# A change to a kernel

A Trainium2 kernel in raw Bass. Each change is traced through the code before it is run; then its result is given, and at the end why.

## The inputs

From the reference program:

~~~python
kernel_name = 'mk_gnn_preln_d2_gnn_r8_20d13c'
~~~

The reference program's inputs, by name, type and shape:

~~~text
x: float32 [1250, 512]
src: int32 [20000]
dst: int32 [20000]
L0_gnn_norm1_g: float32 [512]
L0_gnn_norm1_b: float32 [512]
L0_gnn_norm2_g: float32 [512]
L0_gnn_norm2_b: float32 [512]
L0_gnn_W_conv: float32 [512, 512]
L0_gnn_b_conv: float32 [512]
L0_gnn_Wq: float32 [512, 512]
L0_gnn_Wk: float32 [512, 512]
L0_gnn_Wv: float32 [512, 512]
L0_gnn_Wo: float32 [512, 512]
L0_gnn_proj: float32 [256, 64]
L1_gnn_eps: float32 []
L1_gnn_W1: float32 [512, 1024]
L1_gnn_b1: float32 [1024]
L1_gnn_g1: float32 [1024]
L1_gnn_be1: float32 [1024]
L1_gnn_W2: float32 [1024, 512]
L1_gnn_b2: float32 [512]
L1_gnn_g2: float32 [512]
L1_gnn_be2: float32 [512]
~~~

## The kernel

This version passes the check below. Parts that the changes do not touch are left out, as marked.

~~~python
from contextlib import ExitStack
import concourse.bass as bass
from concourse import mybir
F32 = mybir.dt.float32
F32R = mybir.dt.float32r
F16 = mybir.dt.float16
F8 = mybir.dt.float8e4
I32 = mybir.dt.int32
U8 = mybir.dt.uint8
ALU = mybir.AluOpType
ACT = mybir.ActivationFunctionType
AX = mybir.AxisListType
P = 128
KIB = 1024
N, D, HID, E = 1250, 512, 1024, 20000
# ... lines 16 to 18 left out
T = 10
L = N // T
FB = D // P
# ... lines 22 to 43 left out
Y_OF = [next(j for j, (a, b) in enumerate(Y_TILES) if a <= i < b) for i in range(T)]
# ... lines 45 to 50 left out
NPAR = sum(n for _, n in PARAMS)
PAR0 = {}
for _n, _k in PARAMS:
    PAR0[_n] = sum(k for _, k in PARAMS[:len(PAR0)])
# ... lines 55 to 69 left out
LAST_COLS = {"A32": (850, 300), "A33": (1150, 100)}
END_COLS = [(0, 500), (500, 500), (1000, 250)]
def u_cols(f):
    return END_COLS if f == FB - 1 else COLS
def unit_cols(name):
# ... lines 75 to 81 stand in the diff
    "", "G1 G3 G5 G7 G9 A00 A20 A01 A21", "K0 N1 D1 TA0", "K1 F1 TA1", "PT Q1 WO0", "Q0 N0 WO1",
    "hT0 hT2 hT4 hT6 hT8 P MX0 MX1 MX2 MX3 KV0 KV1 KV2 KV3 O0 O1 O2 O3",
    "hT1 hT3 hT5 hT7 hT9 FR V0 V1 G0 G2 G4 G6 G8 D0 A10 D2 A30 A11"))
    for name in names.split()}
LAST_BANKS = (6, 4, 0, 1, 2, 3, 7, 5)
assert len(LAST_BANKS) == len(LAST)
def plan_banks():
    place, used = {}, [0] * 8
    def take(name, bank):
        place[name] = (bank, used[bank])
        used[bank] += 1
    for slot in SLOTS:
        for name in slot:
            if name in PAIR_BANKS:
                for bank in PAIR_BANKS[name]:
                    take(f"{name}.{bank % 2}", bank)
            elif name in LONE_BANKS:
                take(name, LONE_BANKS[name])
            if name == "K0":
                take("firsts", 7)
                take("chosen1", 5)
                take("chosen0", 4)
    for name, bank in zip(LAST, LAST_BANKS):
        take(name, bank)
    for n, (f, c) in enumerate(A1_FIRST):
        take(f"B{f}{c}", n)
    take("x0", 6)
    take("x1", 7)
    for i in range(T):
        if i >= 2:
            take(f"x{i}", 6)
        take(f"g{i}", 7)
    take("B20", 6)
    for n, (f, c) in enumerate(A1_REST[1:]):
        take(f"B{f}{c}", n)
    n = 5
    for b in range(HB):
        for c in range(NC):
            take(f"Z{b}{c}", n % 8)
            n += 1
    n = 0
    for f in range(FB):
        for c in range(NC):
            take(f"U{f}{c}", n % 6)
            n += 1
        for j in range(len(OUT_TILES) if f < FB - 1 else 0):
            take(f"out{f}{j}", 6 + (3 * f + j) % 2)
    for j, bank in enumerate(END_BANKS):
        take(f"out{FB - 1}{j}", bank)
# ... lines 131 to 140 left out
PLACE = plan_banks()
class Own:
    def __init__(self, eng, sem):
        self.eng, self.sem, self.n = eng, sem, 0
    def mark(self, ins):
        self.n += 1
        ins.then_inc(self.sem, 1)
        return self.n
    def after(self, n):
        self.eng.wait_ge(self.sem, n)
    def step(self, ins):
        self.after(self.mark(ins))
def gnn_kernel(nc, x, src, dst, params, eps, w_conv, wq, wk, wv, wo, proj, w1, w2, out):
    with ExitStack() as ctx:
        sems = {}
        def sem(name):
            if name not in sems:
                sems[name] = ctx.enter_context(nc.semaphore(name))
            return sems[name]
        def place(name, shape, dt, kib):
            pad = nc.sbuf_tensor(name + "_at", [P, int(kib * KIB)], U8)
            pad.__enter__()
            it = nc.sbuf_tensor(name, shape, dt)
            t = it.__enter__()
            it.__exit__(None, None, None)
            pad.__exit__(None, None, None)
            return t
# ... lines 168 to 174 left out
        ident = place("ident", [P, P], F32, 4.5)
# ... lines 176 to 184 left out
        sqr = place("sqr", [P, FB, D], F32, 100)
# ... lines 186 to 190 left out
        granule = place("granule", [P, GPR], F16, 6.6875)
        irregular = place("irregular", [1, 1], I32, 6.90625)
        neg_bc = place("neg_bc", [P, FB], F32, 6.9375)
        falls = place("falls", [L, 1], F16, 7)
# ... lines 195 to 201 stand in the diff
        mv_row = place("mv_row", [L, T, 2], F32, 86.90625)
        bn_tmp = place("bn_tmp", [P, 2, HB], F32, 87)
        bn_s = place("bn_s", [P, HB], F32, 87.09375)
        bn_t = place("bn_t", [P, HB], F32, 87.125)
        ln_tmp = place("ln_tmp", [L, 2, T], F32, 87.15625)
        var_eps = place("var_eps", [P, HB], F32, 7.65625)
        ln_s = place("ln_s", [L, T], F32, 87.25)
        ln_b = place("ln_b", [L, T], F32, 87.3125)
# ... lines 210 to 219 left out
        hh = place("hh", [L, T, D], F16, 45)
        hl = place("hl", [L, T, D], F16, 55)
        hT = place("hT", [P, FB, N], F32, 65)
        ring = place("ring", [P, 2, JOBS, CPL], F16, 112.75)
        S = place("S", [P, 2, JOBS, P], F16, 116.75)
# ... lines 225 to 228 left out
        edges_of = [place(f"edges_of{c}", [P, CHUNKS, w], F16, at) for c, ((_, w), at) in enumerate(zip(COLS, (125.75, 127.53125, 151)))]
# ... lines 230 to 248 left out
        def x_tile(i):
            return x_in[i // 2][:, i % 2, :]
# ... lines 251 to 270 left out
        x1 = place("x1", [L, T, D], F32, 154)
# ... lines 272 to 283 left out
        hring1 = place("hring1", [L, 3, D], F32, 146)
        first_rows = place("first_rows", [L, 2, D // 2], F32, 152)
# ... lines 286 to 290 left out
        banks = [ctx.enter_context(nc.psum_tensor(f"bank{i}", [P, 512], F32)) for i in range(8)]
        full = [sem(f"full{i}") for i in range(8)]
        free = [sem(f"free{i}") for i in range(8)]
        def open_group(eng, name):
            bank, turn = PLACE[name]
            if turn:
                eng.wait_ge(free[bank], turn)
            return banks[bank]
        def close_group(ins, name):
            ins.then_inc(full[PLACE[name][0]], 1)
        def read_group(eng, name):
            bank, turn = PLACE[name]
            eng.wait_ge(full[bank], turn + 1)
            return banks[bank]
        def free_group(ins, name):
            ins.then_inc(free[PLACE[name][0]], 1)
# ... lines 307 to 343 left out
        def _(sp):
            def key_weights(half):
                cols = slice(half * D // 2, (half + 1) * D // 2)
                sp.dma_start(wB[:, :, cols], w_t(wk)[:, :, cols]).then_inc(sem(f"d_wk{half}"), 16)
# ... lines 348 to 361 left out
            sp.dma_start(eps_col[:], eps.broadcast_to([P, 1])).then_inc(sem("d_par"), 16)
# ... lines 363 to 375 left out
            for half in range(2):
                sp.dma_start(w2_s[half][:], w_t(w2)[:, 4 * half:4 * half + 4, :]).then_inc(sem(f"d_w2{half}"), 16)
            sp.wait_ge(full[PLACE["WO1"][0]], PLACE["WO1"][1] + 1)
            sp.wait_ge(sem("s_w1l"), 2)
            for half in range(2):
                for r in ROWS:
                    sp.dma_start(x1[r, 5 * half:5 * half + 5, :], x_t[5 * half:5 * half + 5].rearrange("t l d -> l t d")[r])\
                      .then_inc(sem(f"d_x1{half}"), 16)
# ... lines 384 to 390 left out
        def _(pool):
# ... lines 392 to 418 left out
            def row_scales(i, n, done):
                s, b = ln_s[:, i:i + n], ln_b[:, i:i + n]
                own.step(pool.tensor_tensor(s, ln_tmp[:, 0, i:i + n], minus_half[0:L, 0:n], ALU.pow))
                pool.tensor_tensor(b, ln_tmp[:, 1, i:i + n], s, ALU.mult).then_inc(done, 1)
            def inverse_root(k, done):
                pool.tensor_tensor(bn_tmp[:, 1, k:k + 1], var_eps[:, k:k + 1], minus_half[:, 0:1], ALU.pow).then_inc(done, 1)
            def batch_scales(k, n, g, b, done):
                s, t = bn_s[:, k:k + n], bn_t[:, k:k + n]
                own.step(pool.tensor_tensor(bn_tmp[:, 1, k:k + n], var_eps[:, k:k + n], minus_half[:, 0:n], ALU.pow))
                own.step(pool.tensor_tensor(s, bn_tmp[:, 1, k:k + n], g, ALU.mult))
                own.step(pool.tensor_tensor(bn_tmp[:, 0, k:k + n], mv_f[:, k:k + n, 0], s, ALU.mult))
                pool.tensor_tensor(t, b, bn_tmp[:, 0, k:k + n], ALU.subtract).then_inc(done, 1)
# ... lines 431 to 434 left out
            own.step(pool.tensor_scalar(wcol[:, 1:2], wcol[:, 0:1], 1e-30, None, ALU.add))
# ... lines 436 to 439 left out
            factor = wscale[:, 0:1].broadcast_to([P, FB])
            pool.tensor_tensor(bn_0[:, 0, :], bn_s[:, 0:FB], factor, ALU.mult).then_inc(sem("s_bn0"), 1)
            pool.tensor_tensor(bn_0[:, 1, :], bn_t[:, 0:FB], factor, ALU.mult).then_inc(sem("s_bn0"), 1)
            def normed(i):
# ... lines 444 to 448 left out
                pool.wait_ge(free[PLACE[f"hT{i}"][0]], PLACE[f"hT{i}"][1] + 1)
                for f in range(FB):
                    ins = pool.tensor_scalar(hn[:, i % 2, f, :], hT[:, f, i * L:(i + 1) * L], s[:, f:f + 1], b[:, f:f + 1],
                                             ALU.mult, ALU.add)
# ... lines 453 to 456 left out
            for layer in range(2):
                pool.wait_ge(sem(f"s_mean_w{layer}"), 1)
                m, s = mean_w[layer], scale_w[layer]
                own.step(pool.tensor_scalar(m[:, 1:2], m[:, 0:1], 1e-30, None, ALU.add))
                pool.tensor_tensor(s[:, 0:1], m[:, 1:2], minus_half[:, 0:1], ALU.pow).then_inc(sem(f"s_scale_w{layer}"), 1)
            for f in range(FB - 1):
                pool.wait_ge(sem("s_mv2"), f + 1)
# ... lines 464 to 479 stand in the diff
                nonlocal n
                for f, ci in order:
                    c0, w = COLS[ci]
                    pool.wait_ge(sem("s_agh1"), n + 1)
                    pool.tensor_tensor(agg_lo[:, f, c0:c0 + w], aggf[:, n % 4, 0:w],
                                       agg_hi[:, f, c0:c0 + w], ALU.subtract)\
# ... lines 486 to 489 left out
            def low_z(b):
                pool.wait_ge(sem("s_ah"), b + 1)
                pool.tensor_tensor(a_lo[:, b, :], zr[:, b % 2, :], a_hi[:, b, :], ALU.subtract)\
# ... lines 493 to 504 left out
        def _(act):
# ... lines 506 to 511 left out
            def copy(o, i, scale=1.0):
                return act.activation(o, i, ACT.Copy, scale=scale)
            def rows_T(i):
                ps = read_group(act, f"hT{i}")
                free_group(copy(hT[:, :, i * L:(i + 1) * L],
                                ps[:, 0:FB * L].rearrange("p (f l) -> p f l", f=FB)), f"hT{i}")
            def rows(i):
                x_landed(act, i)
                act.wait_ge(sem("s_rs"), i + 1)
                act.activation(hring[:, i % HR, :], x_tile(i), ACT.Relu,
                               bias=ln_b[:, i:i + 1], scale=ln_s[:, i:i + 1]).then_inc(sem("s_h"), 1)
            SCALE = float(DH) ** -0.25
            def attention(name):
# ... lines 525 to 538 left out
                elif name in ("Q0", "Q1", "K0", "K1"):
                    a, f = "QK".index(name[0]), 2 * int(name[1])
                    ps = read_group(act, name)[:].rearrange("p (f n) -> p f n", f=2)
                    copy(tqk[:, a, f:f + 2, :], ps, SCALE).then_inc(sem("s_tqk"), 1)
                    free_group(act.activation(sq[:, a, f:f + 2, :], ps, ACT.Square, scale=SCALE), name)
                elif name[:2] == "MX":
# ... lines 545 to 555 left out
                    for j, h in enumerate(heads_of(name)):
                        act.wait_ge(sem("s_ek"), h + 1)
                        act.sem_inc(free[PLACE[f"UK{g}.{j}"][0]], 1)
                        act.activation(kf[:, h % 4], kf[:, h % 4], ACT.Identity, bias=keps[:, 0:1], scale=1.0 / 16)\
                           .then_inc(sem("s_kf"), 1)
                elif name[:2] == "UQ":
# ... lines 562 to 566 left out
                    for j, h in enumerate(heads_of(name)):
# ... lines 568 to 573 left out
                        act.sem_inc(free[PLACE[f"UQ{g}.{j}"][0]], 1)
# ... lines 575 to 598 left out
            def weight_squares(layer, half):
                raw_w, junk = ((w1_s, sq1), (w2_s, sq2))[layer]
                act.wait_ge(sem(f"d_w{layer + 1}{half}"), 16)
                if half:
                    act.wait_ge(sem(f"s_ssq_w{layer}"), half)
                act.activation(junk[:], raw_w[half][:], ACT.Square, accum_out=ssq_w[layer][:, half:half + 1])\
                   .then_inc(sem(f"s_ssq_w{layer}"), 1)
            def weight_mean(layer):
                name = f"F{layer + 1}"
                ps = read_group(act, name)
                copy(mean_w[layer][:, 0:1], ps[:, 0:1], 1.0 / (D * HID)).then_inc(sem(f"s_mean_w{layer}"), 1)
                act.wait_ge(sem(f"s_mean_w{layer}"), 1)
                act.sem_inc(free[PLACE[name][0]], 1)
# ... lines 612 to 616 left out
            def conv_high(i):
                ps = read_group(act, f"G{i}")
                copy(hh[:, i, :], ps[0:L, :]).then_inc(sem("s_gh"), 1)
# ... lines 620 to 645 left out
            for t in range(len(SLOTS)):
                for name in [n for n in SLOTS[t] if not late(n)] if t else ():
                    if name == "FR":
                        ps = read_group(act, name)
                        copy(wcol[:, 0:1], ps[:, 0:1], 1.0 / D).then_inc(sem("s_fr"), 1)
                        act.wait_ge(sem("s_fr"), 1)
                        act.sem_inc(free[PLACE[name][0]], 1)
# ... lines 653 to 666 left out
                if t < NW:
                    act.wait_ge(sem("s_win"), t + 1)
                    copy(at_of(AT, t), counts_of(t)).then_inc(sem("s_at"), 1)
# ... lines 670 to 682 left out
            for half in range(2):
                weight_squares(1, half)
            weight_mean(1)
            for half in range(2):
                weight_high(1, half)
            for f in range(FB):
                act.wait_ge(sem("s_bn2"), f + 1)
                for y0, y1 in ([(0, N)], [(0, N)], [(0, L), (L, N)], Y_PIECES[1:])[f]:
                    y = hT[:, f, y0:y1]
                    act.activation(y, y, ACT.Identity, bias=bn_t[:, f:f + 1], scale=bn_s[:, f:f + 1])\
                       .then_inc(sem("s_yna"), 1)
            def rows_T1(i):
                ps = read_group(act, f"g{i}")
                if i == 0:
                    act.wait_ge(sem("s_agg_terms"), 1)
                free_group(act.activation(hT[:, :, i * L:(i + 1) * L],
                                          ps[:, 0:FB * L].rearrange("p (f l) -> p f l", f=FB),
                                          ACT.Identity, scale=agg_terms[:, 3:4]), f"g{i}")
            ps = read_group(act, "x0")
            act.wait_ge(sem("s_x0_stats"), 1)
            copy(x1[:, 0, :], ps[0:L, :]).then_inc(sem("s_x0"), 1)
            act.wait_ge(sem("s_x0"), 1)
            act.sem_inc(free[PLACE["x0"][0]], 1)
            for i in range(T):
                act.wait_ge(sem("s_rsb"), i + 1)
                if i >= 3:
                    act.wait_ge(sem("s_x1h"), i - 2)
                    act.wait_ge(sem("s_hlb"), i - 2)
                    act.wait_ge(full[7], PLACE[f"g{i - 3}"][1] + 1)
# ... lines 712 to 724 stand in the diff
            n = 0
            def high_agg1(order):
                nonlocal n
                for f, ci in order:
                    c0, w = COLS[ci]
                    act.wait_ge(sem("s_agf1"), n + 1)
                    copy(agg_hi[:, f, c0:c0 + w], aggf[:, n % 4, 0:w]).then_inc(sem("s_agh1"), 1)
# ... lines 732 to 734 left out
            def z_out(b, ci):
# ... lines 736 to 738 left out
                ps = read_group(act, f"Z{b}{ci}")
# ... lines 740 to 743 left out
                free_group(ins, f"Z{b}{ci}")
# ... lines 745 to 757 left out
            def u_out(f, ci):
                c0, w = u_cols(f)[ci]
                ps = read_group(act, f"U{f}{ci}")
# ... lines 761 to 764 left out
                free_group(ins, f"U{f}{ci}")
            def u_norm(f):
# ... lines 767 to 769 left out
                if f == FB - 1:
                    for ci in range(NC):
                        bank, turn = PLACE[f"U{f}{ci}"]
                        act.wait_ge(free[bank], turn + 1)
                for j, (t0, t1) in enumerate(out_tiles(f)):
                    if f == FB - 1 and j in END_DVE:
                        continue
# ... lines 777 to 786 left out
            for n, j in enumerate(END_ORDER):
# ... lines 788 to 790 left out
        def _(dve):
            own = Own(dve, sem("own_dve"))
            dve.memset(edge[96:L, :, EROW:], PAD_DST).then_inc(sem("s_pad"), 1)
            def row_terms(i):
                dve.tensor_scalar(ln_tmp[:, 0, i:i + 1], mv_row[:, i, 1:2], LN_EPS, None, ALU.add)
# ... lines 796 to 803 stand in the diff
            dve.wait_ge(sem("d_dst"), 16 * len(EDGE_LOADS))
            own.step(dve.tensor_copy(keys[:], edge[:, 0, 0:EROW + GRAN:GRAN]))
            own.step(dve.memset(keys[0:1, 0:1], -1.0))
            dve.wait_ge(sem("s_from"), 1)
            own.step(dve.tensor_tensor(below[:], lane_from[0:L].unsqueeze(1).broadcast_to([L, GPR + 1, LANES]),
                                       keys[:].unsqueeze(2).broadcast_to([L, GPR + 1, LANES]), ALU.is_gt))
            dve.tensor_tensor(first[:, :, 0:LANES], below[:, 0:GPR, :], below[:, 1:, :], ALU.subtract)\
# ... lines 811 to 813 left out
            def irregular_flag():
                ps = read_group(dve, "firsts")
                own.mark(dve.memset(from_row[:, LANES:], float(EROW * L // GRAN - 1)))
                own.mark(dve.tensor_copy(from_row[:, 0:LANES], ps[0:1, 0:LANES]))
                own.step(dve.tensor_copy(n_falls[:], ps[0:1, P:P + 1]))
                dve.sem_inc(free[PLACE["firsts"][0]], 1)
                own.step(dve.tensor_tensor(span_row[:], from_row[:, 1:], from_row[:, 0:LANES], ALU.subtract))
                own.step(dve.tensor_reduce(longest[:, 0:1], span_row[:], AX.X, ALU.max))
                own.step(dve.tensor_scalar(longest[:, 1:2], longest[:, 0:1], float(REACH - 1), None, ALU.is_gt))
                own.step(dve.tensor_tensor(irregular[:], longest[:, 1:2], n_falls[:], ALU.add))
                dve.sem_inc(sem("s_flag"), 1)
            def twice(a):
                return a.unsqueeze(2).broadcast_to([P, CHUNKS * LANES, 2])
            ps = read_group(dve, "chosen1")[:, 0:CHUNKS * LANES]
            own.step(dve.tensor_scalar(tile16[:], ps, float(L // 2), 1.0 / L, ALU.subtract, ALU.mult))
            free_group(dve.scalar_tensor_tensor(lane2[:], twice(tile16[:]), float(-L), twice(ps), ALU.mult, ALU.add), "chosen1")
            ps = read_group(dve, "chosen0")[:, 0:CHUNKS * LANES]
            own.step(dve.scalar_tensor_tensor(code2[:], twice(ps), float(T), twice(tile16[:]), ALU.mult, ALU.add))
            dve.wait_ge(free[PLACE["chosen1"][0]], PLACE["chosen1"][1] + 1)
            def local_destinations():
                free_group(dve.tensor_scalar(dst2[:], twice(ps), float(TILE_BASE // T), None, ALU.add), "chosen0")
            def edges_of_destinations():
                dve.wait_ge(free[PLACE["chosen0"][0]], PLACE["chosen0"][1] + 1)
# ... lines 837 to 858 left out
            def attention(name):
                if name == "P":
                    ps = read_group(dve, name)
                    free_group(dve.tensor_copy(diag[:], ps[:, 0:32].rearrange("p (a n h) -> p a h n", a=2, n=2)), name)
                    dve.wait_ge(free[PLACE[name][0]], PLACE[name][1] + 1)
                elif name[:2] == "UK":
# ... lines 865 to 868 left out
                    dve.sem_inc(sem("s_kmax"), 1)
                elif name[:2] == "MX":
# ... lines 871 to 874 left out
                    dve.sem_inc(free[PLACE[name][0]], 1)
                    dve.scalar_tensor_tensor(nbk[:, 2 * g:2 * g + 2, :], diag[:, 1, 2 * g:2 * g + 2, :], -1.0,
                                             kmaxall[:, 2 * g:2 * g + 2].unsqueeze(2).broadcast_to([P, 2, 2]),
                                             ALU.mult, ALU.subtract).then_inc(sem("s_nbk"), 1)
                elif name[:2] == "UQ":
                    for j, h in enumerate(heads_of(name)):
                        ps = read_group(dve, f"{name}.{j}")
                        own.step(dve.tensor_reduce(qmax[:, h, :], ps[:].rearrange("p (n m) -> p n m", n=2), AX.X, ALU.max))
                        dve.scalar_tensor_tensor(nbq[:, h, :], diag[:, 0, h, :], -1.0, qmax[:, h, :],
                                                 ALU.mult, ALU.subtract).then_inc(sem("s_nbq"), 1)
# ... lines 885 to 895 left out
                elif name[:2] == "DX":
# ... lines 897 to 900 left out
                    with dve.If_lt(none_r, flag_r):
                        far.step(dve.tensor_scalar(d, ps, 1.0, wscale[:, 0:1], ALU.max, ALU.mult))
                        far.step(dve.reciprocal(d, d))
                        dve.sem_inc(free[PLACE[name][0]], 1)
                    with dve.Else():
                        dve.sem_inc(free[PLACE[name][0]], 1)
                    dve.end_ifs()
                elif name[0] == "D":
# ... lines 909 to 911 left out
                    dve.wait_ge(free[PLACE[name][0]], PLACE[name][1] + 1)
                    own.step(dve.tensor_scalar(d, d, 1.0, wscale[:, 0:1], ALU.max, ALU.mult))
                    n_deg[0] = own.mark(dve.reciprocal(d, d))
                elif name[:2] == "WO":
# ... lines 916 to 922 left out
                    dve.sem_inc(free[PLACE[name][0]], 1)
            n_deg = [0]
            def weight_low(layer, half):
                dve.wait_ge(sem(f"s_w{layer + 1}h"), half + 1)
# ... lines 927 to 929 left out
                dve.scalar_tensor_tensor(lo[:, ks, :], raw_w[half][:], scale_w[layer][:, 0:1], hi[:, ks, :],
                                         ALU.mult, ALU.subtract).then_inc(sem(f"s_w{layer + 1}l"), 1)
            def aggregate_terms():
# ... lines 933 to 939 left out
                dve.sem_inc(sem("s_agg_terms"), 1)
            def undo_terms():
# ... lines 942 to 947 left out
                dve.sem_inc(sem("s_undo"), 1)
            def feature_stats(f, ci, ap):
                return dve.bn_stats(st_f[:, f, ci, :], ap)
            def tile_stats(i):
# ... lines 952 to 955 left out
                for k in range(a, b):
                    dve.wait_ge(free[PLACE[f"hT{k}"][0]], PLACE[f"hT{k}"][1] + 1)
                for f in range(FB):
                    own.mark(dve.bn_stats(st_1[:, f, group, :], hT[:, f, a * L:b * L]))
            def normed_parts(i):
# ... lines 961 to 964 left out
                dve.tensor_tensor(hn_lo[:, i % 2], hn[:, i % 2], hn_hi[:, i % 2], ALU.subtract).then_inc(sem("s_hns"), 1)
# ... lines 966 to 969 left out
            made = dve.alloc_register("groups_made")
# ... lines 971 to 973 left out
            def low_counts(t):
# ... lines 975 to 978 left out
                with dve.Else():
                    dve.wait_ge(sem("s_win"), t + 1)
                    dve.sem_inc(sem(f"s_lo{t % 2}"), 1)
            far = Own(dve, sem("own_far"))
            def further_edges(t):
                with dve.If_lt(none_r, flag_r):
# ... lines 985 to 991 left out
                    with dve.Fori(0, EROW // FAR) as i:
                        dve.wait_ge(sem("s_grp"), dve.snap(made, min_val=1, max_val=1 << 20))
# ... lines 994 to 1006 left out
            def mean_rows(name):
# ... lines 1008 to 1014 left out
                if name in RAW:
                    dve.wait_ge(free[PLACE[name][0]], PLACE[name][1] + 1)
# ... lines 1017 to 1019 left out
                else:
                    ps = read_group(dve, name)
                    free_group(dve.tensor_tensor(tmp, ps[:, 0:w], rdb[:, c0:c0 + w], ALU.mult), name)
                    dve.wait_ge(free[PLACE[name][0]], PLACE[name][1] + 1)
# ... lines 1024 to 1056 left out
            for t in range(NW):
# ... lines 1058 to 1066 left out
                for name in SLOTS[t - 1] if t else ():
                    if name[:2] == "hT":
                        tile_stats(int(name[2]))
                        if name == f"hT{T - 1}":
                            own.after(own.n)
                            for f in range(FB):
                                own.mark(dve.bn_aggr(mv_f[:, f, :], st_1[:, f, 0:len(STAT_TILES)].rearrange("p c s -> p (c s)")))
                            own.after(own.n)
                            feature_terms(0, FB).then_inc(sem("s_mv1"), 1)
                if t == SPLIT_AT:
                    dve.wait_ge(sem("s_wch"), 1)
                    dve.scalar_tensor_tensor(wC_lo[:], wC[:], wscale[:, 0:1], wC_hi[:], ALU.mult, ALU.subtract)\
# ... lines 1079 to 1092 left out
            def last_scales(k, g, b, root, done, meanwhile=lambda: None):
                taken = own.mark(dve.scalar_tensor_tensor(bn_tmp[:, 0, k:k + 1], mv_f[:, k, 0:1], -1.0, g, ALU.mult, ALU.mult))
                meanwhile()
                dve.wait_ge(root, 1)
                own.mark(dve.tensor_tensor(bn_s[:, k:k + 1], bn_tmp[:, 1, k:k + 1], g, ALU.mult))
                own.after(taken)
                own.step(dve.scalar_tensor_tensor(bn_t[:, k:k + 1], bn_tmp[:, 1, k:k + 1], bn_tmp[:, 0, k:k + 1], b,
                                                  ALU.mult, ALU.add))
                dve.sem_inc(done, 1)
# ... lines 1102 to 1147 stand in the diff
                c0, w = COLS[ci]
                if k == 0:
                    dve.wait_ge(free[7], PLACE["g9"][1] + 1)
                ps = read_group(dve, f"B{f}{ci}")
                if k >= 4:
                    dve.wait_ge(sem("s_agl1"), k - 3)
                ins = dve.scalar_tensor_tensor(aggf[:, k % 4, 0:w], ps[:, 0:w], agg_terms[:, 1:2],
                                               hT[:, f, c0:c0 + w], ALU.mult, ALU.add).then_inc(sem("s_agf1"), 1)
                dve.wait_ge(sem("s_agf1"), k + 1)
                dve.sem_inc(free[PLACE[f"B{f}{ci}"][0]], 1)
            def z_stats(b, ci):
                c0, w = COLS[ci]
                bank, turn = PLACE[f"Z{b}{ci}"]
                dve.wait_ge(free[bank], turn + 1)
                own.mark(feature_stats(b, ci, zr[:, b % 2, c0:c0 + w]))
# ... lines 1163 to 1165 left out
            for b in range(HB):
# ... lines 1167 to 1173 left out
                own.after(own.n)
                own.step(feature_moments(b))
                feature_terms(b, 1).then_inc(sem("s_mvz"), 1)
            for ci, (c0, w) in enumerate(COLS):
# ... lines 1178 to 1180 left out
                dve.tensor_tensor(a_lo[:, HB - 1, c0:c0 + w], z, hi, ALU.subtract)\
                   .then_inc(sem("s_al_last"), 1)
            dve.wait_ge(sem("s_x1h"), T)
            def out_added(f, j):
                dve.sem_inc(free[PLACE[f"out{f}{j}"][0]], 1)
                dve.sem_inc(sem("s_out"), 1)
# ... lines 1187 to 1200 left out
            for f in range(FB):
                for ci in range(NC):
                    c0, w = u_cols(f)[ci]
                    bank, turn = PLACE[f"U{f}{ci}"]
                    if f < FB - 1:
                        dve.wait_ge(free[bank], turn + 1)
# ... lines 1207 to 1228 left out
            for ci in range(NC):
                bank, turn = PLACE[f"U{f}{ci}"]
                dve.wait_ge(free[bank], turn + 1)
            for j in END_DVE:
                t0, t1 = END_TILES[j]
                dve.tensor_scalar(orr[:, f % 2, t0 * L:t1 * L], ur[:, f % 2, t0 * L:t1 * L], bn_s[:, f:f + 1],
                                  bn_t[:, f:f + 1], ALU.mult, ALU.add).then_inc(sem(f"s_e{j}"), 1)
            out_add(f, END_ORDER)
        @block.tensor
        def _(pe):
            def mm(o, l, r, start, stop):
                return pe.matmul(o, l, r, start=start, stop=stop, skip_group_check=True)
            def keep_busy(n, ps):
                for _ in range(n):
                    mm(ps[:, 0:COLS[0][1]], ones16[:], ones16[:, 0:1].broadcast_to([P, COLS[0][1]]), True, True)
# ... lines 1244 to 1266 left out
            def turn_rows(i, rows, slots, h_done, name):
                pe.wait_ge(sem(h_done), i + 1)
                ps = open_group(pe, name)
                for f in range(FB):
                    ins = pe.transpose(ps[:, f * L:(f + 1) * L], rows[:, i % slots, f * P:(f + 1) * P], ident[0:L, 0:L])
                close_group(ins, name)
# ... lines 1273 to 1293 left out
            def released(name):
                bank, turn = PLACE[name]
                pe.wait_ge(free[bank], turn + 1)
# ... lines 1297 to 1299 left out
            def attention(name):
# ... lines 1301 to 1312 left out
                if name[:2] == "DX":
# ... lines 1314 to 1323 left out
                    with pe.Else():
                        pe.sem_inc(full[PLACE[name][0]], 1)
# ... lines 1326 to 1514 left out
            def count(ps, t, j, start, stop):
                k = j // CHUNKS
                return mm(ps[:, k * CPL:(k + 1) * CPL], S[:, t % 2, j, :], ring[:, t % 2, j, :], start, stop)
            for t in range(NW):
                for name in SLOTS[t]:
# ... lines 1520 to 1524 left out
                    keep_busy(SPARE.get(name, 0), banks[0])
# ... lines 1526 to 1532 left out
                ps = banks[COUNT_BANK[t]]
# ... lines 1534 to 1536 left out
                with pe.If_lt(none_r, flag_r):
                    count(ps, t, JOBS - 1, False, True).then_inc(sem("s_grp"), 1)
                    mm(ps[:, 0:CODES], zeros16[0:L, 0:1].broadcast_to([L, P]), iota_code[0:L, :], True, False)
                    far_ring = ring[0:L, t % 2].rearrange("p (j k) n -> p j (k n)", j=FAR)
                    with pe.Fori(0, EROW // FAR):
                        pe.reg_add(seen, seen, 1)
                        pe.wait_ge(sem("s_hotx"), pe.snap(seen, min_val=1, max_val=1 << 20))
                        for j in range(FAR):
                            ins = mm(ps[:, 0:CODES], S[0:L, t % 2, j, :], far_ring[:, j, :], False, False)
                        ins.then_inc(sem("s_grp"), 1)
                    mm(ps[:, 0:1], ones16[0:L, :], zeros16[0:L, 0:1], False, True).then_inc(sem("s_win"), 1)
                with pe.Else():
                    pe.sem_inc(sem("s_grp"), 1)
                    count(ps, t, JOBS - 1, False, True).then_inc(sem("s_win"), 1)
                pe.end_ifs()
# ... lines 1552 to 1561 stand in the diff
                    ps = open_group(pe, name) if k == 0 else banks[PLACE[name][0]]
                    fs = slice(f * P, (f + 1) * P)
                    mm(ps[:, 0:w], hh[:, k, fs], AT[:, k, c0:c0 + w], k == 0, False)
                    ins = mm(ps[:, 0:w], hl[:, k, fs], AT[:, k, c0:c0 + w], False, k == T - 1)
                    if k == T - 1:
                        close_group(ins, name)
            def rest_first(tiles):
# ... lines 1569 to 1574 stand in the diff
            def agg1_extra():
                pe.wait_ge(sem("s_hlb"), T)
                with pe.If_lt(none_r, flag_r):
                    for f, ci in A1_FIRST:
                        c0, w = COLS[ci]
                        fs = slice(f * P, (f + 1) * P)
                        for k in range(T):
                            for h in (hh, hl):
                                mm(banks[PLACE[f"B{f}{ci}"][0]][:, 0:w], h[:, k, fs], ATlo[:, k, c0:c0 + w], False, False)
                pe.end_ifs()
            def y_done(i, f):
                if f == FB - 1 and i == 0:
                    pe.wait_ge(sem("s_ynd"), 1)
                else:
                    pe.wait_ge(sem("s_yna"), (1, 2, 3 if i == 0 else 4, 4 + Y_OF[i])[f])
            spare = open_group(pe, "B02")
            keep_busy(6, spare)
            for i in range(T):
                ps = open_group(pe, f"x{i}")
                if i == 0:
                    pe.wait_ge(sem("d_x10"), 32)
                    mm(ps[0:L, :], ident[0:L, 0:L], x1[:, 0, :], True, False)
                for f in range(FB):
                    y_done(i, f)
                    if i == 0:
# ... lines 1600 to 1621 stand in the diff
                aggregate("B", (2, 3), ci)
            pe.wait_ge(sem("s_w1l"), 2)
            for b in range(HB):
                for ci in range(NC):
                    c0, w = COLS[ci]
                    if b == 0:
                        pe.wait_ge(sem("s_agl1"), len(A1_FIRST) + 2 * (ci + 1))
                    ps = open_group(pe, f"Z{b}{ci}")
                    bs = slice(b * P, (b + 1) * P)
                    ins = split3(ps, w, (lambda k: w1_hi[:, k, bs], lambda k: w1_lo[:, k, bs]),
                                 (lambda k: agg_hi[:, k, c0:c0 + w], lambda k: agg_lo[:, k, c0:c0 + w]), range(FB))
                    close_group(ins, f"Z{b}{ci}")
            def out_rows(f, pieces):
                for j in pieces:
# ... lines 1636 to 1640 left out
                    ps = open_group(pe, f"out{f}{j}")
                    for i in range(t0, t1):
                        ins = pe.transpose(ps[0:L, (i - t0) * P:(i - t0 + 1) * P],
                                           orr[:, f % 2, i * L:(i + 1) * L], ident[:])
                    close_group(ins, f"out{f}{j}")
            for f in range(FB):
                fs = slice(f * P, (f + 1) * P)
                if f == 0:
                    pe.wait_ge(sem("s_w2l"), 2)
                    for k in range(HB):
                        for ci in range(NC):
# ... lines 1652 to 1656 left out
                            ps = open_group(pe, f"U{f}{ci}") if k == 0 else banks[PLACE[f"U{f}{ci}"][0]]
# ... lines 1658 to 1696 left out
~~~

## The check

Each version is built for the chip and then run in the instruction-level simulator with its race detector on. The run must end, and the outputs must be finite and agree with the reference within bounds. A version can fail by a data race, a semaphore race, a deadlock, NaN or inf, wrong values, a read of memory that it has not written, or a refusal by the build. The simulator fills memory that was never written with NaN and refuses most reads of bytes that still belong to an earlier tile.

## Change 1, to the kernel above

~~~diff
--- before.py
+++ after.py
@@ -75,7 +75,7 @@
     return LAST_COLS.get(name, COLS[min(int(name[2]), NC - 1)])
 A1_FIRST = [(f, c) for f in (0, 1) for c in range(NC)]
 A1_REST = [(f, c) for c in range(NC) for f in (2, 3)]
-FIRST_TILES = 2
+EARLY = 3 * D // 4
 STAT_TILES = [(0, 4), (4, 8), (8, 9), (9, 10)]
 PAIR_BANKS = {f"UK{g}": (2, 3) for g in range(4)} | {f"{u}{g}": (4, 5) for g in range(4) for u in ("UQ", "QT")}
 LONE_BANKS = {name: bank for bank, names in enumerate((
@@ -195,7 +195,7 @@
         keys = place("keys", [L, GPR + 1], F16, 7.03125)
         n_falls = place("n_falls", [1, 1], F32, 7.0625)
         longest = place("longest", [1, 2], F32, 7.09375)
-        st_row = place("st_row", [L, 2, 6], F32, 7.46875)
+        st_row = place("st_row", [L, 2, 2, 6], F32, 7.46875)
         att255 = place("att255", [P, FB], F32, 7.5625)
         st_f = place("st_f", [P, HB, NC + 1, 6], F32, 85.5)
         mv_f = place("mv_f", [P, HB, 2], F32, 86.84375)
@@ -464,16 +464,22 @@
                 batch_scales(f, 1, pcol("n2g", f), pcol("n2b", f), sem("s_bn2"))
             pool.wait_ge(sem("s_mv2"), FB)
             inverse_root(FB - 1, sem("s_root2"))
-            def add_rows(i):
+            def later_low(i):
+                columns = slice(D // 2, D)
                 pool.wait_ge(sem("s_hb"), i + 1)
                 pool.wait_ge(sem("s_hhb"), i + 1)
+                pool.tensor_tensor(hl[:, i, columns], hring1[:, i % 3, columns], hh[:, i, columns], ALU.subtract)\
+                    .then_inc(sem("s_hlb"), 1)
+            def add_rows(i):
+                pool.wait_ge(sem("s_hl_first"), i + 1)
                 pool.tensor_tensor(x1[:, i, :], x1[:, i, :], hring1[:, i % 3, :], ALU.add).then_inc(sem("s_x1h"), 1)
             for i in range(T):
                 pool.wait_ge(sem("s_mvb"), i + 1)
                 row_scales(i, 1, sem("s_rsb"))
-                if i >= 2:
-                    add_rows(i - 2)
-            add_rows(T - 2)
+                if i:
+                    later_low(i - 1)
+                    add_rows(i - 1)
+            later_low(T - 1)
             add_rows(T - 1)
             n = 0
             def low_agg1(order):
@@ -712,13 +718,9 @@
                 def normed_rows(o, columns, done):
                     act.activation(o[:, columns], x1[:, i, columns], ACT.Relu,
                                    bias=ln_b[:, i:i + 1], scale=ln_s[:, i:i + 1]).then_inc(sem(done), 1)
-                if i < FIRST_TILES:
-                    normed_rows(hh[:, i, :], slice(0, D // 2), "s_hh_first")
-                    normed_rows(hh[:, i, :], slice(D // 2, D), "s_hhb")
-                    normed_rows(hring1[:, i % 3, :], slice(0, D), "s_hb")
-                else:
-                    normed_rows(hring1[:, i % 3, :], slice(0, D), "s_hb")
-                    normed_rows(hh[:, i, :], slice(0, D), "s_hhb")
+                normed_rows(hh[:, i, :], slice(0, D // 2), "s_hh_first")
+                normed_rows(hh[:, i, :], slice(D // 2, D), "s_hhb")
+                normed_rows(hring1[:, i % 3, :], slice(0, D), "s_hb")
                 if i:
                     rows_T1(i - 1)
             rows_T1(T - 1)
@@ -796,8 +798,8 @@
                 return dve.tensor_scalar(ln_tmp[:, 1, i:i + 1], mv_row[:, i, 0:1], -1.0, None, ALU.mult)
             def row_stats(i):
                 x_landed(dve, i)
-                own.step(dve.bn_stats(st_row[:, i % 2, :], x_tile(i)))
-                own.step(dve.bn_aggr(mv_row[:, i, :], st_row[:, i % 2, :]))
+                own.step(dve.bn_stats(st_row[:, i % 2, 0, :], x_tile(i)))
+                own.step(dve.bn_aggr(mv_row[:, i, :], st_row[:, i % 2, 0, :]))
                 row_terms(i).then_inc(sem("s_mv"), 1)
             for i in range(3):
                 row_stats(i)
@@ -1102,46 +1104,48 @@
             k, y = FB - 1, hT[:, FB - 1, 0:L]
             last_scales(k, pcol("n2g", k), pcol("n2b", k), sem("s_root2"), sem("s_bn2"))
             dve.tensor_scalar(y, y, bn_s[:, k:k + 1], bn_t[:, k:k + 1], ALU.mult, ALU.add).then_inc(sem("s_ynd"), 1)
-            def first_low(i):
+            half = slice(0, D // 2)
+            def first_rows_of(i):
                 dve.wait_ge(sem("s_rsb"), i + 1)
                 if i == 0:
                     dve.wait_ge(sem("s_x0"), 1)
-                half = slice(0, D // 2)
-                own.step(dve.tensor_scalar(first_rows[:, i, :], x1[:, i, half], ln_s[:, i:i + 1], ln_b[:, i:i + 1],
-                                           ALU.mult, ALU.add))
+                own.mark(dve.scalar_tensor_tensor(first_rows[:, i % 2, :], x1[:, i, half], ln_s[:, i:i + 1],
+                                                  ln_b[:, i:i + 1].broadcast_to([L, D // 2]), ALU.mult, ALU.add))
+                return own.n
+            def first_low(i, made):
+                own.after(made)
                 dve.wait_ge(sem("s_hh_first"), i + 1)
-                dve.scalar_tensor_tensor(hl[:, i, half], first_rows[:, i, :], 0.0, hh[:, i, half], ALU.max, ALU.subtract)\
+                dve.scalar_tensor_tensor(hl[:, i, half], first_rows[:, i % 2, :], 0.0, hh[:, i, half], ALU.max, ALU.subtract)\
                    .then_inc(sem("s_hl_first"), 1)
-            def low_rows(i):
-                dve.wait_ge(sem("s_hb"), i + 1)
-                dve.wait_ge(sem("s_hhb"), i + 1)
-                columns = slice(D // 2 if i < FIRST_TILES else 0, D)
-                dve.tensor_tensor(hl[:, i, columns], hring1[:, i % 3, columns], hh[:, i, columns], ALU.subtract)\
-                   .then_inc(sem("s_hlb"), 1)
+            def half_stats(i, n):
+                own.mark(dve.bn_stats(st_row[:, i % 2, n, :], x1[:, i, n * D // 2:(n + 1) * D // 2]))
+            def moments(i):
+                own.after(own.n)
+                own.step(dve.bn_aggr(mv_row[:, i, :], st_row[:, i % 2].rearrange("p c s -> p (c s)")))
+                row_terms(i).then_inc(sem("s_mvb"), 1)
             for i in range(T):
                 if i % 5 == 0:
                     dve.wait_ge(sem(f"d_x1{i // 5}"), 32)
+                if i == 0:
+                    dve.wait_ge(sem("s_x0_early"), 1)
+                    own.mark(dve.bn_stats(st_row[:, 0, 0, :], banks[PLACE["x0"][0]][0:L, 0:EARLY]))
                 ps = read_group(dve, f"x{i}")
                 if i == 0:
-                    dve.bn_stats(st_row[:, 0, :], ps[0:L, :]).then_inc(sem("s_x0_stats"), 1)
+                    dve.bn_stats(st_row[:, 0, 1, :], ps[0:L, EARLY:D]).then_inc(sem("s_x0_stats"), 1)
                     dve.wait_ge(sem("s_x0_stats"), 1)
-                    own.step(dve.bn_aggr(mv_row[:, 0, :], st_row[:, 0, :]))
-                    row_terms(0).then_inc(sem("s_mvb"), 1)
+                    moments(0)
                     continue
-                ins = dve.tensor_tensor(x1[:, i, :], ps[0:L, :], x1[:, i, :], ALU.add)
-                free_group(ins, f"x{i}")
-                if 0 < i <= FIRST_TILES:
-                    first_low(i - 1)
+                free_group(dve.tensor_tensor(x1[:, i, :], ps[0:L, :], x1[:, i, :], ALU.add), f"x{i}")
+                if i == 1:
+                    first_low(0, first_rows_of(0))
                 dve.wait_ge(free[PLACE[f"x{i}"][0]], PLACE[f"x{i}"][1] + 1)
-                own.step(dve.bn_stats(st_row[:, i % 2, :], x1[:, i, :]))
-                own.step(dve.bn_aggr(mv_row[:, i, :], st_row[:, i % 2, :]))
-                row_terms(i).then_inc(sem("s_mvb"), 1)
-                if i == FIRST_TILES:
-                    for k in range(i):
-                        low_rows(k)
-                elif i > FIRST_TILES:
-                    low_rows(i - 1)
-            low_rows(T - 1)
+                half_stats(i, 0)
+                made = first_rows_of(i - 1) if i > 1 else None
+                half_stats(i, 1)
+                if i > 1:
+                    first_low(i - 1, made)
+                moments(i)
+            first_low(T - 1, first_rows_of(T - 1))
             undo_terms()
             own.after(own.n)
             for k, (f, ci) in enumerate(A1_FIRST + A1_REST):
@@ -1552,10 +1556,7 @@
             for name in SLOTS[NW] + LAST:
                 attention(name)
             def agg1_rows(k):
-                if k < FIRST_TILES:
-                    pe.wait_ge(sem("s_hl_first"), k + 1)
-                else:
-                    pe.wait_ge(sem("s_hlb"), k + 1)
+                pe.wait_ge(sem("s_hl_first"), k + 1)
                 for f, ci in A1_FIRST:
                     c0, w = COLS[ci]
                     name = f"B{f}{ci}"
@@ -1569,6 +1570,7 @@
                 f, ci = A1_REST[0]
                 ps, fs = open_group(pe, f"B{f}{ci}"), slice(f * P, (f + 1) * P)
                 c0, w = COLS[ci]
+                pe.wait_ge(sem("s_hlb"), tiles)
                 for k in range(tiles):
                     mm(ps[:, 0:w], hh[:, k, fs], AT[:, k, c0:c0 + w], k == 0, False)
                     mm(ps[:, 0:w], hl[:, k, fs], AT[:, k, c0:c0 + w], False, False)
@@ -1600,22 +1602,20 @@
                         ins = mm(ps[0:L, f * P:(f + 1) * P], hT[:, f, 0:L], ident[:], False, f == FB - 1)
                     else:
                         ins = pe.transpose(ps[0:L, f * P:(f + 1) * P], hT[:, f, i * L:(i + 1) * L], ident[:])
+                    if i == 0 and (f + 1) * P == EARLY:
+                        ins.then_inc(sem("s_x0_early"), 1)
                 close_group(ins, f"x{i}")
                 if i < 3:
-                    keep_busy(6 if i else 4, spare)
-                if 2 <= i < 2 + FIRST_TILES:
+                    keep_busy((4, 5, 1)[i], spare)
+                if i >= 2:
                     agg1_rows(i - 2)
                     turn_rows(i - 2, hring1, 3, "s_hb", f"g{i - 2}")
-                elif i >= 2:
-                    turn_rows(i - 2, hring1, 3, "s_hb", f"g{i - 2}")
-                    agg1_rows(i - 2)
-            for i in (T - 2, T - 1):
-                if i == T - 1:
-                    rest_first(i)
-                turn_rows(i, hring1, 3, "s_hb", f"g{i}")
-                if i == T - 1:
-                    agg1_extra()
-                agg1_rows(i)
+            agg1_rows(T - 2)
+            turn_rows(T - 2, hring1, 3, "s_hb", f"g{T - 2}")
+            rest_first(T - 1)
+            turn_rows(T - 1, hring1, 3, "s_hb", f"g{T - 1}")
+            agg1_extra()
+            agg1_rows(T - 1)
             aggregate("B", (2,), 0, summed=T - 1)
             aggregate("B", (3,), 0)
             for ci in range(1, NC):
~~~

### Trace

1. Hunks in order.
- `FIRST_TILES` goes; `EARLY = 3 * D // 4` = 384.
- `st_row` grows to [L, 2, 2, 6].
- Pool: `later_low` makes columns 256:512 of `hl`, counting `s_hlb`; `add_rows` waits on `s_hl_first` and runs one tile behind instead of two.
- ACT: every tile now makes hh first half, hh second half, then `hring1`.
- DVE: `row_stats` is indexed to the new shape. `first_rows` becomes a two-slot ring, and `first_low` covers all tiles. Row statistics are taken in halves. An early `bn_stats` reads `x0` in PSUM on `s_x0_early`.
- PE: `agg1_rows` waits only on `s_hl_first`; `rest_first` waits on `s_hlb`; the f = 2 matmul of x0 increments `s_x0_early`; the filler counts and the order of the turns change.

2. Does the larger `st_row` touch `att255`? Start 7.46875 KiB = 7648 bytes. Size 2·2·6·4 = 96, so the end is 7744 = 7.5625 KiB, exactly where `att255` starts. It fits. The first use, `st_row[:, i % 2, 0, :]`, still has six values per partition.

3. Are the x0 statistics well formed? The two parts hold 384 and 128 columns. `STAT_TILES` of four, four, one and one tiles are already aggregated through `bn_aggr`, so unequal group sizes are in use in the passing code. `moments(0)` starts with `own.after(own.n)`, covering the early part, and the later part is covered by `dve.wait_ge(sem("s_x0_stats"), 1)`. Both slots of `st_row[:, 0]` are written before the read.

4. Does `first_rows` get overwritten too soon? Tile 0 uses slot 0, tile 1 slot 1, tile 2 slot 0. For tile 2, `first_rows_of(2)` waits for `s_rsb` ≥ 3. Pool gives that in its trip 2, after trip 1 ran `add_rows(0)`, which waited for `s_hl_first` ≥ 1, the completion of `first_low(0)`. So the old read is finished. For tile 9, `s_rsb` ≥ 10 follows `add_rows(7)`, which waited for `s_hl_first` ≥ 8. The slot is safe. The write-then-read is closed by `own.after(made)`.

5. Is the new `scalar_tensor_tensor` legal? Inputs are `x1` and the broadcast `ln_b`, both in SBUF from partition 0, with `ln_s` as a [P, 1] scalar. Only one instruction is involved and no PSUM operand. The VectorE outputs are ordinary SBUF buffers. `ln_s` and `ln_b` of tile i are written before `s_rsb` reaches i + 1, since `row_scales` steps `s` and increments on `b`.

6. Can `x1` be changed while it is being read? `add_rows(i)` waits for `s_hl_first` ≥ i + 1, after the DVE read of `x1[:, i, half]`. The ACT reads are covered because `later_low(i)` just before it on Pool waits for `s_hb` and `s_hhb`. The statistics reads ended before `s_mvb`, through `own.after(own.n)`. For tile 0 the copy into `x1` precedes the DVE read through `s_x0`.

7. Is `hl` complete at each PE read? `A1_FIRST` has f in (0, 1), columns 0:256, supplied by `s_hl_first`; `first_low` itself waited for the first half of `hh`. `A1_REST` has f in (2, 3), columns 256:512, supplied by Pool. `rest_first(9)` waits for `s_hlb` ≥ 9, and `agg1_extra` waits for `s_hlb` ≥ 10 before the later aggregates. `later_low` waits for `s_hhb`, so the second half of `hh` is there.

8. Can the rows chain close a cycle? DVE trip 1 needs `s_rsb` ≥ 1 and `s_hh_first` ≥ 1, both from tile 0. DVE trip 5 needs `s_rsb` ≥ 5, from Pool trip 4, which needs `s_mvb` ≥ 5 from DVE trip 4. Pool trip 5 then needs `s_mvb` ≥ 6, after `first_low(4)`, so `add_rows(4)` finds its count. ACT tile 5 needs `s_x1h` ≥ 3 and `s_hlb` ≥ 3, given by Pool trip 3, and the full of `g2`, which PE makes in its trip 4 after `agg1_rows(2)` with `s_hl_first` ≥ 3, from DVE trip 3. At the end, `rest_first(9)` needs `later_low(8)` in Pool trip 9, and `agg1_extra` needs `later_low(9)`, which depends only on ACT's tile 9. ACT's tile 9 needs full of `g6`, made earlier. No cycle shows.

9. What orders the early read of x0? `plan_banks` has `take("x0", 6)`. PE, i = 0: the identity matmul writes all 512 columns, then f = 0, 1, 2 accumulate into columns 0:384. At f = 2, `(f + 1) * P == EARLY` holds (3·128 = 384), so that matmul increments `s_x0_early`. PE then calls `y_done(0, 3)`, which waits only for `s_ynd` ≥ 1, and issues the f = 3 matmul into columns 384:512 of bank 6.
DVE issues the instruction that increments `s_ynd`, then waits for `s_x0_early` and runs `dve.bn_stats(st_row[:, 0, 0, :], banks[PLACE["x0"][0]][0:L, 0:EARLY])`, reading bank 6.

10. Is there any edge between that read and the f = 3 matmul? The early read is marked only on `own_dve`, which no printed PE line waits on at this place. The matmul waits for `s_ynd`, raised by the DVE instruction before the read, not by the read. Nor does the read wait for the matmul: `read_group(dve, "x0")` comes after it. The two are unordered in both directions.

11. Do disjoint columns save it? 0:384 and 384:512 share no bytes, but both are in bank 6 on partitions 0:125, so the same quadrants. The Trainium skill's PSUM page says that a TensorE write and a VectorE read in one bank and quadrant at once collide even at disjoint columns; the hardware does not arbitrate, and the reads mostly come back wrong. The order must come from a semaphore, and here none exists.

12. Is overlap likely as well as allowed? If f = 2 is finished by the time `s_ynd` rises, which is the natural use of the early read, that one event releases the PE matmul while DVE passes its already met wait and starts the read. Both start at about the same moment. The former code read `x0` only after `read_group`, when the group had closed. ACT's reading of the bank also waits for `s_x0_stats`, which keeps it off the DVE reads.

13. Remaining places: `keep_busy((4, 5, 1)[i], spare)` still writes the `B02` bank before its group opens with `k == 0`; only counts change. `s_x0_early` has one incrementer and one waiter, value 1, so no semaphore race shows there.

14. Weighing: space, ring reuse, split `hl` production and the wait chain all close. The unordered same-bank access by VectorE and TensorE on bank 6 remains, met at the very first row tile. The only doubt is whether the check judges the conflict by bank or by bytes; it names PSUM bank conflicts as races. The forecast is a data race in the form of a bank conflict on x0.

Verdict before the run: it fails with a data race (chance of passing: 24 in 100).

### Result

The version failed with a data race.

~~~text
PsumBankConflict: PSUM bank conflict (core 0): PE WRITE(bank6) and the earlier DVE READ(bank6) both use PSUM bank 6, partitions 0-31, and nothing orders them: the earlier instruction is DVE instruction #285 and engine PE is only synchronized with DVE instructions through #284.
Prior Instruction I-2769 : DVE BNStats wait:S[s_x0_early]>=1 out=[dt.float32@st_row_set:[[24, 125], [1, 6]]] in=[dt.float32@bank6_set:[[512, 125], [1, 384]]]  update:S[own_dve]++1
Current Instruction I-5368 :  PE Matmult wait:S[s_ynd]>=1 out=[dt.float32@bank6_set+384:[[512, 125], [1, 128]]] in=[dt.float32@ident_set:[[128, 128], [1, 128]], dt.float32@hT_set+3750:[[5000, 128], [1, 125]]] start_tensor_calc=False stop_tensor_calc=True tile_size=(128, 128) tile_position=(0, 0)  update:S[full6]++1
  Fil
~~~

## Trying a fix

Steps 9 to 11 found it: DVE #285 is the early `bn_stats`; I-5368 is the f = 3 matmul into `bank6_set+384`, held only by `s_ynd`, hence #284. The matmul needs that read's completion. Separately, `agg1_extra` reads tile 9's first `hl` half without `s_hl_first`; that gap is mended too.

~~~diff
--- before.py
+++ after.py
@@ -1129,5 +1129,6 @@
                 if i == 0:
                     dve.wait_ge(sem("s_x0_early"), 1)
-                    own.mark(dve.bn_stats(st_row[:, 0, 0, :], banks[PLACE["x0"][0]][0:L, 0:EARLY]))
+                    dve.bn_stats(st_row[:, 0, 0, :], banks[PLACE["x0"][0]][0:L, 0:EARLY]).then_inc(sem("s_x0_read"), 1)
+                    dve.wait_ge(sem("s_x0_read"), 1)
                 ps = read_group(dve, f"x{i}")
                 if i == 0:
@@ -1577,4 +1578,5 @@
             def agg1_extra():
                 pe.wait_ge(sem("s_hlb"), T)
+                pe.wait_ge(sem("s_hl_first"), T)
                 with pe.If_lt(none_r, flag_r):
                     for f, ci in A1_FIRST:
@@ -1600,4 +1602,6 @@
                     y_done(i, f)
                     if i == 0:
+                        if f * P == EARLY:
+                            pe.wait_ge(sem("s_x0_read"), 1)
                         ins = mm(ps[0:L, f * P:(f + 1) * P], hT[:, f, 0:L], ident[:], False, f == FB - 1)
                     else:
~~~

The f = 3 matmul now follows the completed early read, and the later read still follows `full6`. The read needs only `s_x0_early` from f = 2 and the loaded `x1`, so no cycle forms; DVE's own wait covers the aggregation. `s_x0_read` has one increment. `first_low(9)` does not need `agg1_extra`, so that wait ends too. The remaining risk is one more semaphore and a hidden second fault in the reordered row chain, which looks closed. Chance of passing: 84 in 100.

The patched version passed the check.

The run confirms that waiting for `s_x0_read` removes the bank conflict in the simulator; the patched version was not run on a chip. The patch cures the fault but gives up the overlap of the early read with the f = 3 matmul. The `agg1_extra` wait closes a real gap, yet no run tested it alone. The forecast's "needs only `s_x0_early`" is false: in program order the read also follows `last_scales`, which waits for `s_root2`.

## Why change 1 failed

Two engines in one PSUM bank and quadrant need an order in one direction, whichever columns they use; the rule comes from the Trainium skill's PSUM page, and the check enforces it. Before the change, `read_group` put the whole DVE read after the closing f = 3 matmul.

A chip would be harmed if the two overlap in time: that page measures `PSUM_COLLISION` and wrong read data for a TensorE write beside a VectorE read.

The trace in hindsight. The forecast before the first run was right. Steps 9 to 11 decided it and hold; step 6 holds too, through `own.after(own.n)` in `moments`. The result settles step 14's doubt: the checker judges by bank. Step 14 also says of the check that "it names PSUM bank conflicts as races"; its text lists data races and does not name bank conflicts.

Step 7 is false for `agg1_extra`, and so is step 14 where it says that the split `hl` production closes. `agg1_extra` runs before `agg1_rows(T - 1)` and, in its branch, reads columns 0:256 of `hl` for all ten tiles after waiting only for `s_hlb` ≥ T. Pool's `later_low(T - 1)` raises that count without waiting for `first_low(T - 1)`, so nothing printed orders the read of tile 9's first half after its write. No run reported this gap; it is read from the code, and the patched version closes it with a wait for `s_hl_first` ≥ T.

Step 8 is false where it says that `later_low(9)` "depends only on ACT's tile 9". In Pool's program order it also follows `add_rows(8)`, which waits for `s_hl_first` ≥ 9. No cycle follows, since `first_low(8)` is in DVE trip 9 and does not need `agg1_extra`. That count covers tile 8 but not tile 9, so the gap in `agg1_extra` stays.

To carry over. When a PSUM accumulation is read before its group closes, check that the read is ordered after every earlier matmul into that bank and quadrant, and that every later one is ordered after the read's completion, even where columns are disjoint. One wait before the first later matmul is enough on the in-order matmul queue. A signal from an instruction before the read does not give that order.
